# A change to a kernel

A Trainium2 kernel in raw Bass. Each change is traced through the code before it is run; then its result is given, and at the end why.

## The inputs

From the reference program:

~~~python
kernel_name = 'mk_xattn_ffn_d1_seqx_r8_16c7c4'
~~~

The reference program's inputs, by name, type and shape:

~~~text
x: float32 [4, 256, 256]
ctx_1024: float32 [4, 256, 128]
L0_xattn_in_proj_w: float32 [256, 128]
L0_xattn_conv_w: float32 [256, 1, 4]
L0_xattn_conv_b: float32 [256]
L0_xattn_x_proj_w: float32 [40, 256]
L0_xattn_dt_proj_w: float32 [256, 8]
L0_xattn_dt_proj_b: float32 [256]
L0_xattn_A_log: float32 [256, 16]
L0_xattn_D: float32 [256]
L0_ffn_gate_w: float32 [256, 16]
L0_ffn_expert_bias: float32 [16]
L0_ffn_shared_gate_w: float32 [256, 128]
L0_ffn_shared_up_w: float32 [256, 128]
L0_ffn_shared_down_w: float32 [128, 256]
L0_ffn_experts_gate_up: float32 [16, 256, 256]
L0_ffn_experts_down: float32 [16, 128, 256]
~~~

## The kernel

This version passes the check below. Parts that the changes do not touch are left out, as marked.

~~~python
from contextlib import ExitStack
import concourse.bass as bass
from concourse import mybir
import numpy as np
ALU = mybir.AluOpType
ACT = mybir.ActivationFunctionType
F32 = mybir.dt.float32
BF16 = mybir.dt.bfloat16
U32 = mybir.dt.uint32
AX_X = mybir.AxisListType.X
P = 128
LN2 = 0.6931471805599453
ATANH = (2.0000000012778267, 0.6666639578183403, 0.4002308285536912, 0.27970779753899433, 0.2818452560443701)
C4 = ATANH[4]
FACTORS = [(-r.real, r.imag ** 2) for r in np.roots(ATANH[::-1]) if r.imag > 0]
def block_kernel(nc, x, ctxT_in, inwT_in, taps_in, small_in, gu_in, dn_in, out):
    B, L, H = x.shape
    DM = ctxT_in.shape[0]
    K = taps_in.shape[1]
    E = gu_in.shape[1] - 1
    F = dn_in.shape[0]
    DI, NS, R = 256, 16, 8
    HB = DI // P
    LB = L // P
    NT = B * LB
    BH = 2
    TH = B // BH
    C = BH * L
    NBC = 2 * NS
    NPROJ = 3 * NBC + R
    TOPK = 2
    NJ = E + (TOPK * NT * P - E) // P
    SMALL = small_in.shape[1]
    assert C == 512 and DM == P and F == P and HB == 2 and LB == 2 and H == HB * P and NBC == 32
    EPS = 1e-5
    WARM = 24
    with ExitStack() as stack:
        def sb(name, shape, dt=F32):
            return stack.enter_context(nc.sbuf_tensor(name, shape, dt))
        def sem(name):
            return stack.enter_context(nc.semaphore(name))
        bank = [stack.enter_context(nc.psum_tensor(f"bank{i}", [P, 512], F32)) for i in range(8)]
        ctxT = sb("ctxT", [P, B, K - 1 + L])
        inwT = sb("inwT", [P, HB, P])
        cw_rep = sb("cw_rep", [P, HB, K, P])
# ... lines 46 to 49 left out
        def view(at, *dims):
            n = int(np.prod(dims))
            v = small[:, at:at + n]
            return v if len(dims) == 1 else v.rearrange(f"p (a b) -> p a b", a=dims[0])
        projT = view(0, HB, NPROJ)
        cb_sb, db_sb, d_sb = (view(HB * NPROJ + i * HB, HB) for i in range(3))
# ... lines 56 to 59 left out
        ident = sb("ident", [P, P])
# ... lines 61 to 63 left out
        soft_c = sb("soft_c", [P, 3])
# ... lines 65 to 68 left out
        u_sb, dt_sb, dtu_sb, zs_sb = (scan_in[:, i, :].rearrange("p (a h c) -> p a h c", a=TH, h=HB) for i in range(4))
        du_sb = sb("du_sb", [P, TH, HB, C])
# ... lines 71 to 73 left out
        soft = {n: sb(f"soft_{n}", [P, TH, HB, C]) for n in ("abs", "relu", "s", "t", "v")}
# ... lines 75 to 89 left out
        xh_dram = nc.dram_tensor("xh_dram", [NT * P, H], F32).ap()
        y_dram = nc.dram_tensor("y_dram", [NJ * P, H], F32).ap()
# ... lines 92 to 97 left out
        both = sb("both", [P, NT, E], BF16)
# ... lines 99 to 103 left out
        before = sb("before", [P, P], BF16)
# ... lines 105 to 149 left out
        rowsel_ready = sem("rowsel_ready")
        taps_ready = sem("taps_ready")
        conv_done = sem("conv_done")
        u_ready = sem("u_ready")
        proj_done = sem("proj_done")
        dl_copied = sem("dl_copied")
        split = sem("split")
        dtp_done = sem("dtp_done")
        soft_act = sem("soft_act")
        soft_consts = sem("soft_consts")
        soft_dve = sem("soft_dve")
        du_ready = sem("du_ready")
        dtu_ready = sem("dtu_ready")
        bn = sem("bn")
        var_ready = sem("var_ready")
        rstd_ready = sem("rstd_ready")
        nmr_ready = sem("nmr_ready")
        z_ready = sem("z_ready")
        a_exp = sem("a_exp")
        a_ready = sem("a_ready")
        decay_zeroed = sem("decay_zeroed")
        brep_made = sem("brep_made")
        brep_copied = sem("brep_copied")
        crep_made = sem("crep_made")
        decay_ready = sem("decay_ready")
        dbu_ready = sem("dbu_ready")
        scanned = sem("scanned")
        hc_ready = sem("hc_ready")
        summed = sem("summed")
        du_added = sem("du_added")
        yz_ready = sem("yz_ready")
        yz_T = sem("yz_T")
        x1_ready = sem("x1_ready")
        xh_ready = sem("xh_ready")
        xh_out = sem("xh_out")
        consts_e = sem("consts_e")
        counted = sem("counted")
        inverted = sem("inverted")
        tokens_ready = sem("tokens_ready")
# ... lines 189 to 214 left out
        hT_ready = sem("hT_ready")
        down_done = sem("down_done")
        o_base = sem("o_base")
        o_ready = sem("o_ready")
        conv_ps = [bank[4], bank[5], bank[6], bank[7]]
        proj_ps = [bank[0], bank[1]]
        dtp_ps = [bank[2], bank[3], bank[4], bank[5]]
        y_ps = [bank[0], bank[1]]
        b_ps, c_ps = bank[2], bank[3]
        decay_ps = [[bank[4], bank[5]], [bank[6], bank[7]]]
        yT_ps = [bank[0], bank[1], bank[2], bank[3]]
        def picked_row(k, t):
            return picked[k][:].rearrange("p a h c -> p (a h c)")[:, t * H:(t + 1) * H]
        def act_stage(th, i, h):
            return th * 8 * HB + (HB * i + h + 1 if i < 4 else 4 * HB + 4 * h + i - 3)
        def dve_stage(th, i, h):
            return th * 4 * HB + (h + 1 if i == 0 else HB + 3 * h + i)
        block = stack.enter_context(nc.Block())
        @block.sync
        def _(sp):
            sp.dma_start(ctxT[:], ctxT_in).then_inc(in_first, 16)
            sp.dma_start(cw_rep[:], taps_in.partition_broadcast(P)).then_inc(in_taps, 16)
            sp.dma_start(x_sb[:], x.rearrange("b (t p) d -> p b t d", p=P)).then_inc(in_x, 16)
            sp.dma_start(gu_sb[:], gu_in).then_inc(in_ffn, 16)
            sp.dma_start(dn_sb[:], dn_in).then_inc(in_ffn, 16)
            sp.wait_ge(xh_ready, NT)
            sp.dma_start(xh_dram.rearrange("(t p) d -> p t d", p=P), xh).then_inc(xh_out, 16)
            with sp.Fori(0, NJ) as j:
                sp.wait_ge(y_moved, j + 1)
                sp.dma_start(y_dram[bass.ds(j * P, P), :], rows[:, bass.ds(j, 1), :].rearrange("p a d -> p (a d)")).then_inc(y_out, 16)
# ... lines 245 to 249 left out
        def _(pool):
            nc.gpsimd.memset(ident[:], 0.0).then_inc(ident_zeroed, 1)
            nc.gpsimd.memset(minus_half[:], -0.5).then_inc(consts, 1)
            for i, c in enumerate((float(np.log(C4)), FACTORS[0][0], FACTORS[1][0])):
                nc.gpsimd.memset(soft_c[:, i:i + 1], c).then_inc(soft_consts, 1)
            pool.wait_ge(ident_zeroed, 1)
            nc.gpsimd.affine_select(out=ident[:], in_=ident[:], compare_op=ALU.not_equal, fill=1.0, base=0,
                                    pattern=[[-1, P]], channel_multiplier=1).then_inc(ident_ready, 1)
            nc.gpsimd.iota(expert_no[:], [[1, E]], base=0, channel_multiplier=0,
                           allow_small_or_imprecise_dtypes=True).then_inc(consts, 1)
            nc.gpsimd.iota(count_up[:], [[1, P]], base=0, channel_multiplier=0,
                           allow_small_or_imprecise_dtypes=True).then_inc(consts_e, 1)
            nc.gpsimd.iota(block_no[:], [[P, NT]], base=0, channel_multiplier=0,
                           allow_small_or_imprecise_dtypes=True).then_inc(consts_e, 1)
            nc.gpsimd.iota(row_no[:], [[0, 1]], base=0, channel_multiplier=1,
                           allow_small_or_imprecise_dtypes=True).then_inc(consts_e, 1)
            nc.gpsimd.iota(block_t[:], [[0, TOPK], [1, NT]], base=0, channel_multiplier=0,
                           allow_small_or_imprecise_dtypes=True).then_inc(consts_e, 1)
            nc.gpsimd.memset(zeros_e[:], 0.0).then_inc(consts_e, 1)
            nc.gpsimd.memset(ones[:], 1.0).then_inc(consts_e, 1)
# ... lines 270 to 276 left out
            for k in range(TH * HB):
                th, h = divmod(k, HB)
                pool.wait_ge(u_ready, k + 1)
                nc.gpsimd.tensor_scalar(du_sb[:, th, h, :], u_sb[:, th, h, :], d_sb[:, h:h + 1], 1.0,
                                        ALU.mult, ALU.mult).then_inc(du_ready, 1)
            def step_input(th):
                for h in range(HB):
                    pool.wait_ge(soft_dve, dve_stage(th, 3, h))
                    nc.gpsimd.tensor_tensor(dtu_sb[:, th, h, :], dt_sb[:, th, h, :], u_sb[:, th, h, :],
                                            ALU.mult).then_inc(dtu_ready, 1)
            def drive(th, j, q):
                pool.wait_ge(brep_copied, j + 1)
                for h in range(HB):
                    if not (isinstance(j, int) and j < 2):
                        pool.wait_ge(scanned, HB * j - 2 * HB + h + 1)
                    nc.gpsimd.tensor_tensor(dbu[:, q, h, :], dtu_sb[:, th, h, :], brep[:, q, :],
                                            ALU.mult).then_inc(dbu_ready, 1)
            for th in range(TH):
                step_input(th)
# ... lines 296 to 316 left out
        def _(act):
# ... lines 318 to 320 left out
            def make_u(k):
                th, h = divmod(k, HB)
                act.wait_ge(conv_done, k + 1)
                nc.scalar.activation(u_sb[:, th, h, :], conv_ps[k][:], ACT.Silu,
                                     bias=cb_sb[:, h:h + 1]).then_inc(u_ready, 1)
            def make_z(b):
                for h in range(HB):
                    t = b * HB + h
                    nc.scalar.activation(zs_sb[:, b // BH, h, (b % BH) * L:(b % BH + 1) * L], x_sb[:, b, h, :],
                                         ACT.Silu, bias=nmr[:, t:t + 1], scale=rstd[:, t:t + 1]).then_inc(z_ready, 1)
            act.wait_ge(in_small, 16)
            make_u(0)
            make_u(1)
            act.wait_ge(nmr_ready, 1)
            make_z(0)
            make_z(1)
            make_u(2)
            make_z(2)
            def soft_parts(th):
                return {n: [v[:, th, h, :] for h in range(HB)] for n, v in soft.items()}
            def softplus_parts(th):
                w = soft_parts(th)
                for h in range(HB):
                    act.wait_ge(dtp_done, th * HB + h + 1)
                    nc.scalar.activation(w["abs"][h], dtp_ps[th * HB + h][:], ACT.Abs,
                                         bias=db_sb[:, h:h + 1]).then_inc(soft_act, 1)
                for h in range(HB):
                    nc.scalar.activation(w["relu"][h], dtp_ps[th * HB + h][:], ACT.Relu,
                                         bias=db_sb[:, h:h + 1]).then_inc(soft_act, 1)
            def softplus_exps(th):
                w = soft_parts(th)
                for h in range(HB):
                    act.wait_ge(soft_act, act_stage(th, 0, h))
                    nc.scalar.activation(w["s"][h], w["abs"][h], ACT.Exp, scale=-1.0).then_inc(soft_act, 1)
                for h in range(HB):
                    act.wait_ge(soft_act, act_stage(th, 2, h))
                    nc.scalar.activation(w["t"][h], w["s"][h], ACT.Ln, bias=1.0, scale=0.5).then_inc(soft_act, 1)
                for h in range(HB):
                    act.wait_ge(soft_dve, dve_stage(th, 0, h))
                    nc.scalar.activation(w["s"][h], w["v"][h], ACT.Exp, scale=-1.0, bias=soft_c[:, 0:1]).then_inc(soft_act, 1)
                    act.wait_ge(soft_act, act_stage(th, 4, h))
                    nc.scalar.activation(w["t"][h], w["s"][h], ACT.Square, scale=1.0 / C4).then_inc(soft_act, 1)
                    act.wait_ge(soft_act, act_stage(th, 5, h))
                    nc.scalar.activation(w["abs"][h], w["t"][h], ACT.Square, bias=soft_c[:, 1:2]).then_inc(soft_act, 1)
                    nc.scalar.activation(w["v"][h], w["t"][h], ACT.Square, bias=soft_c[:, 2:3]).then_inc(soft_act, 1)
            softplus_parts(0)
            make_z(3)
            make_u(3)
            nc.scalar.preload_act_table_set("natural_log_exp_and_others")
            nc.scalar.activation(A_sb[:], al_sb, ACT.Exp).then_inc(a_exp, 1)
            act.wait_ge(soft_consts, 3)
            softplus_exps(0)
            softplus_parts(1)
            softplus_exps(1)
            def decay(th, n, j, q):
                first = isinstance(j, int) and j < 2
                act.wait_ge(brep_made, j + 1)
                if not first:
                    act.wait_ge(dbu_ready, HB * j - HB)
                nc.scalar.copy(brep[:, q, :], b_ps[:]).then_inc(brep_copied, 1)
                for h in range(HB):
                    if not first:
                        act.wait_ge(scanned, HB * j - 2 * HB + h + 1)
                    v = decay_ps[q][h][:].rearrange("p (b l) -> p b l", b=BH)[:, :, 1:]
                    d = dt_sb[:, th, h, :].rearrange("p (b l) -> p b l", b=BH)[:, :, 1:]
                    nc.scalar.activation(v, d, ACT.Exp, scale=A_sb[:, h, bass.ds(n, 1)]).then_inc(decay_ready, 1)
            act.wait_ge(a_ready, 1)
            act.wait_ge(decay_zeroed, 2 * HB)
            for th in range(TH):
                act.wait_ge(soft_dve, dve_stage(th, 3, HB - 1))
                for q in range(2):
                    decay(th, q, th * NS + q, q)
                with act.Fori(1, NS // 2) as m:
                    for q in range(2):
                        decay(th, m * 2 + q, m * 2 + (th * NS + q), q)
            nc.scalar.preload_act_table(ACT.Sigmoid)
            for i in range(4):
                act.wait_ge(xh_T, i + 1)
                nc.scalar.copy(xhT.rearrange("p k t q -> p (k t q)")[:, i * 512:(i + 1) * 512], bank[i][:]).then_inc(xh_c, 1)
            act.wait_ge(logits, 1)
            nc.scalar.activation(score[:].rearrange("p t e -> p (t e)"), bank[4][:, 0:NT * E], ACT.Sigmoid).then_inc(scored, 1)
            nc.scalar.preload_act_table(ACT.Silu)
            def gate(t):
                act.wait_ge(gu_made, t + 1)
                if t >= 2:
                    act.wait_ge(hm_ready, t - 1)
                nc.scalar.activation(sg[:, t % 2, :], bank[4 + t % 2][:, 0:F], ACT.Silu).then_inc(silu_done, 1)
            def move_hT(t):
                act.wait_ge(h_T, t + 1)
                if t >= 2:
                    act.wait_ge(down_done, t - 1)
                nc.scalar.copy(hT[:, t % 2, :], bank[6 + t % 2][:, 0:P]).then_inc(hT_ready, 1)
# ... lines 413 to 420 left out
            def expert_gate(j, q):
                act.wait_ge(egu_made, j + 1)
                if not (isinstance(j, int) and j < 2):
                    act.wait_ge(ehm_ready, j - 1)
                nc.scalar.activation(sg[:, q, :], bank[2 + q][:, 0:F], ACT.Silu).then_inc(esilu_done, 1)
            def expert_hT(j, q):
                act.wait_ge(eh_T, j + 1)
                if not (isinstance(j, int) and j < 2):
                    act.wait_ge(edown_done, j - 1)
                nc.scalar.copy(hT[:, q, :], bank[4 + q][:, 0:P]).then_inc(ehT_ready, 1)
            def expert_y(j, q):
                act.wait_ge(edown_done, j + 1)
                nc.scalar.copy(rows[:, bass.ds(j, 1), :].rearrange("p a d -> p (a d)"), bank[6 + q][:, 0:H]).then_inc(y_moved, 1)
# ... lines 434 to 448 left out
        def _(dve):
            dve.wait_ge(in_first, 32)
            dve.wait_ge(in_taps, 16)
            for h in range(HB):
                nc.vector.tensor_tensor(wkT[:, h, :, :], inwT[:, h, :].unsqueeze(1).to_broadcast([P, K, P]),
                                        cw_rep[:, h, :, :], ALU.mult).then_inc(taps_ready, 1)
            def stats(phase):
                for t in range(NT):
                    nc.vector.bn_stats(st6[:, t, :], x_sb[:, t // LB, t % LB, :]).then_inc(bn, 1)
                for t in range(NT):
                    dve.wait_ge(bn, phase * 2 * NT + t + 1)
                    nc.vector.bn_aggr(mv[:, t, :], st6[:, t, :]).then_inc(bn, 1)
                dve.wait_ge(bn, phase * 2 * NT + 2 * NT)
                nc.vector.tensor_scalar(ve[:], mv[:, :, 1], EPS, None, ALU.add).then_inc(var_ready, 1)
            dve.wait_ge(in_x, 16)
            stats(0)
            dve.wait_ge(ident_ready, 1)
            idn = [ident[0:3 * NBC, q * NBC:(q + 1) * NBC] for q in range(3)]
            nc.vector.tensor_tensor(rowsel1[:], idn[0], idn[1], ALU.add).then_inc(rowsel1_ready, 1)
            dve.wait_ge(rowsel1_ready, 1)
            nc.vector.tensor_tensor(rowsel1[:], rowsel1[:], idn[2], ALU.add).then_inc(rowsel1_ready, 1)
            dve.wait_ge(rstd_ready, 1)
            nc.vector.scalar_tensor_tensor(out=nmr[:], in0=mv[:, :, 0], scalar=-1.0, in1=rstd[:],
                                           op0=ALU.mult, op1=ALU.mult).then_inc(nmr_ready, 1)
            dve.wait_ge(rowsel1_ready, 2)
            nc.vector.tensor_copy(rowsel[:], rowsel1[:].unsqueeze(2).to_broadcast([3 * NBC, NBC, P])).then_inc(rowsel_ready, 1)
            def copy_dl(th):
                dve.wait_ge(proj_done, th + 1)
                nc.vector.tensor_copy(dl_sb[3 * NBC:NPROJ, th, :], proj_ps[th][3 * NBC:NPROJ, :]).then_inc(dl_copied, 1)
            def split_bc(th):
                X = proj_ps[th][0:3 * NBC, :]
                c = 5 * th
                nc.vector.tensor_copy(bc3[:, th, :], X).then_inc(split, 1)
                dve.wait_ge(split, c + 1)
                nc.vector.tensor_tensor(bc_res[:, th, :], X, bc3[:, th, :], ALU.subtract).then_inc(split, 1)
                dve.wait_ge(split, c + 2)
                for q in (1, 2):
                    rows = slice(q * NBC, (q + 1) * NBC)
                    nc.vector.tensor_copy(bc3[rows, th, :], bc_res[rows, th, :]).then_inc(split, 1)
                dve.wait_ge(split, c + 4)
                nc.vector.tensor_tensor(bc3[rows, th, :], bc_res[rows, th, :], bc3[rows, th, :],
                                        ALU.subtract).then_inc(split, 1)
            def softplus(th):
                w = {n: [v[:, th, h, :] for h in range(HB)] for n, v in soft.items()}
                for h in range(HB):
                    dve.wait_ge(soft_act, act_stage(th, 3, h))
                    nc.vector.scalar_tensor_tensor(out=w["v"][h], in0=w["abs"][h], scalar=LN2, in1=w["t"][h],
                                                   op0=ALU.add, op1=ALU.add).then_inc(soft_dve, 1)
                for h in range(HB):
                    dve.wait_ge(soft_act, act_stage(th, 7, h))
                    for i, (n, m, (_, d)) in enumerate((("v", "s", FACTORS[1]), ("abs", "v", FACTORS[0]))):
                        nc.vector.scalar_tensor_tensor(out=w["v"][h], in0=w[n][h], scalar=d, in1=w[m][h],
                                                       op0=ALU.add, op1=ALU.mult).then_inc(soft_dve, 1)
                        dve.wait_ge(soft_dve, dve_stage(th, i + 1, h))
                    nc.vector.tensor_tensor(dt_sb[:, th, h, :], w["v"][h], w["relu"][h], ALU.add).then_inc(soft_dve, 1)
            copy_dl(0)
            split_bc(0)
            copy_dl(1)
            dve.wait_ge(a_exp, 1)
            nc.vector.tensor_scalar(A_sb[:], A_sb[:], -1.0, None, ALU.mult).then_inc(a_ready, 1)
            softplus(0)
            split_bc(1)
            dve.wait_ge(u_ready, TH * HB)
            dve.wait_ge(soft_act, act_stage(1, 1, HB - 1))
            for q in range(2):
                for h in range(HB):
                    nc.vector.memset(decay_ps[q][h][:].rearrange("p (b l) -> p b l", b=BH)[:, :, 0:1],
                                     0.0).then_inc(decay_zeroed, 1)
            softplus(1)
            def scan(j, q):
                first = isinstance(j, int) and j < 2
                for h in range(HB):
                    dve.wait_ge(decay_ready, HB * j + h + 1)
                    dve.wait_ge(dbu_ready, HB * j + h + 1)
                    if not (isinstance(j, int) and j == 0):
                        dve.wait_ge(hc_ready, HB * j - HB + h + 1)
                    nc.vector.tensor_tensor_scan(hst[:, h, :], decay_ps[q][h][:], dbu[:, q, h, :], 0.0,
                                                 ALU.mult, ALU.add).then_inc(scanned, 1)
                dve.wait_ge(crep_made, j + 1)
                for h in range(HB):
                    dve.wait_ge(scanned, HB * j + h + 1)
                    if not first:
                        dve.wait_ge(summed, HB * j - 2 * HB + h + 1)
                    nc.vector.tensor_tensor(hc[:, q, h, :], hst[:, h, :], c_ps[:], ALU.mult).then_inc(hc_ready, 1)
            def gate_y(th):
                dve.wait_ge(z_ready, NT)
                dve.wait_ge(summed, HB * NS * (th + 1))
                for h in range(HB):
                    nc.vector.tensor_tensor(yz[:, th, h, :], y_ps[h][:], zs_sb[:, th, h, :], ALU.mult).then_inc(yz_ready, 1)
            for th in range(TH):
                scan(th * NS, 0)
                if th >= 1:
                    gate_y(th - 1)
                scan(th * NS + 1, 1)
                with dve.Fori(1, NS // 2) as m:
                    for q in range(2):
                        scan(m * 2 + (th * NS + q), q)
            gate_y(TH - 1)
            for b in range(B):
                dve.wait_ge(yz_T, b + 1)
                xv = x_sb[:, b, :, :]
                nc.vector.tensor_tensor(xv, yT_ps[b][:].rearrange("p (t d) -> p t d", t=LB), xv, ALU.add).then_inc(x1_ready, 1)
            dve.wait_ge(x1_ready, B)
            stats(1)
            dve.wait_ge(rstd_ready, 2)
            for t in range(NT):
                nc.vector.tensor_scalar(xh[:, t, :], x_sb[:, t // LB, t % LB, :], mv[:, t, 0:1], rstd[:, t:t + 1],
                                        ALU.subtract, ALU.mult).then_inc(xh_ready, 1)
            step = [0]
            def link(ins):
                step[0] += 1
                ins.then_inc(route, 1)
                dve.wait_ge(route, step[0])
            def shared(t):
                dve.wait_ge(silu_done, t + 1)
                if t >= 2:
                    dve.wait_ge(h_T, t - 1)
                nc.vector.tensor_tensor(hm[:, t % 2, :], bank[4 + t % 2][:, F:2 * F], sg[:, t % 2, :],
                                        ALU.mult).then_inc(hm_ready, 1)
            dve.wait_ge(scored, 1)
            link(nc.vector.tensor_tensor(biased[:], score[:], bias_sb.unsqueeze(1).to_broadcast([P, NT, E]), ALU.add))
# ... lines 570 to 582 left out
            dve.wait_ge(route, step[0])
            nc.vector.tensor_tensor(both[:], chosen[:, 0], chosen[:, 1], ALU.add).then_inc(both_ready, 1)
            shared(0)
            flat = chosen[:].rearrange("p k t e -> p k (t e)")
# ... lines 587 to 639 left out
            def move_rows(j, q):
                dve.wait_ge(rows_T, j + 1)
                if not (isinstance(j, int) and j < 2):
                    dve.wait_ge(egu_made, j - 1)
                nc.vector.tensor_copy(rowsT[:, q, :, :], bank[q][:, 0:H].rearrange("p (k s) -> p k s", k=HB)).then_inc(rowsT_ready, 1)
            def expert_gated(j, q):
                dve.wait_ge(esilu_done, j + 1)
                if not (isinstance(j, int) and j < 2):
                    dve.wait_ge(eh_T, j - 1)
                nc.vector.tensor_tensor(hm[:, q, :], bank[2 + q][:, F:2 * F], sg[:, q, :], ALU.mult).then_inc(ehm_ready, 1)
            move_rows(0, 0)
            for j in range(2):
# ... lines 652 to 659 left out
            for t in range(NT):
                dve.wait_ge(picked_in[t], 16 * TOPK)
                nc.vector.scalar_tensor_tensor(out=o_sb[:, t, :], in0=picked_row(0, t), scalar=weight[:, 0, t:t + 1],
                                               in1=o_sb[:, t, :], op0=ALU.mult, op1=ALU.add).then_inc(first_added, 1)
                dve.wait_ge(first_added, t + 1)
                nc.vector.scalar_tensor_tensor(out=o_sb[:, t, :], in0=picked_row(1, t), scalar=weight[:, 1, t:t + 1],
                                               in1=o_sb[:, t, :], op0=ALU.mult, op1=ALU.add).then_inc(o_ready, 1)
        @block.tensor
        def _(pe):
            def conv(k):
                th, h = divmod(k, HB)
                pe.wait_ge(taps_ready, h + 1)
                for i in range(K):
                    last = nc.tensor.matmul(conv_ps[k][:], wkT[:, h, i, :], ctxT[:, th * BH:(th + 1) * BH, i:i + L],
                                            start=(i == 0), stop=(i == K - 1))
                last.then_inc(conv_done, 1)
            def proj(th):
                pe.wait_ge(u_ready, (th + 1) * HB)
                for h in range(HB):
                    last = nc.tensor.matmul(proj_ps[th][0:NPROJ, :], projT[:, h, :], u_sb[:, th, h, :],
                                            start=(h == 0), stop=(h == HB - 1))
                last.then_inc(proj_done, 1)
            def steps(th):
                pe.wait_ge(dl_copied, th + 1)
                for h in range(HB):
                    nc.tensor.matmul(dtp_ps[th * HB + h][:], dpT[:, h, :], dl_sb[3 * NBC:NPROJ, th, :],
                                     start=True, stop=True).then_inc(dtp_done, 1)
            pe.wait_ge(ident_ready, 1)
            for _ in range(WARM):
                nc.tensor.matmul(dtp_ps[0][:, 0:P], ident[:], ident[:], start=True, stop=True)
            pe.wait_ge(in_first, 32)
            conv(0)
            conv(1)
            pe.wait_ge(in_small, 16)
            proj(0)
            conv(2)
            steps(0)
            conv(3)
            proj(1)
            steps(1)
            def spread_b(th, n, j):
                if not (isinstance(j, int) and j == 0):
                    pe.wait_ge(brep_copied, j)
                nc.tensor.matmul(b_ps[:], sel(n), bc3[:, th, :], start=True, stop=True).then_inc(brep_made, 1)
            def spread_c(th, n, j):
                if not (isinstance(j, int) and j == 0):
                    pe.wait_ge(hc_ready, HB * j)
                nc.tensor.matmul(c_ps[:], sel(n + NS), bc3[:, th, :], start=True, stop=True).then_inc(crep_made, 1)
            def sel(m):
                return rowsel[:, m, :] if isinstance(m, int) else \
                    rowsel[:].rearrange("r n q -> r (n q)")[:, bass.ds(m * P, P)]
            def add_state(j, q, opens=False):
                for h in range(HB):
                    nc.tensor.matmul(y_ps[h][:], ident[:], hc[:, q, h, :], start=opens, stop=False,
                                     skip_group_check=True).then_inc(summed, 1)
            def add_du(th):
                pe.wait_ge(du_ready, HB * (th + 1))
                for h in range(HB):
                    last = nc.tensor.matmul(y_ps[h][:], ident[:], du_sb[:, th, h, :], start=False, stop=False,
                                            skip_group_check=True)
                last.then_inc(du_added, 1)
            pe.wait_ge(rowsel_ready, 1)
            pe.wait_ge(split, 5)
            pe.wait_ge(soft_act, act_stage(0, 1, HB - 1))
            spread_b(0, 0, 0)
            for th in range(TH):
                j0 = th * NS
                spread_b(th, 1, j0 + 1)
                spread_c(th, 0, j0)
                if th >= 1:
                    add_state(j0 - 1, 1)
                spread_b(th, 2, j0 + 2)
                spread_c(th, 1, j0 + 1)
                if th >= 1:
                    pe.wait_ge(yz_ready, HB * th)
                else:
                    pe.wait_ge(split, 5 * TH)
                add_state(j0, 0, opens=True)
                add_du(th)
                with pe.Fori(1, NS // 2 - 1) as m:
# ... lines 740 to 750 left out
                add_state(j0 + NS - 2, 0)
            pe.wait_ge(hc_ready, TH * NS * HB)
            add_state(TH * NS - 1, 1)
            pe.wait_ge(yz_ready, HB * TH)
            for b in range(B):
                th, i = divmod(b, BH)
                for t in range(LB):
                    for h in range(HB):
                        last = nc.tensor.transpose(yT_ps[b][:, t * H + h * P:t * H + (h + 1) * P],
                                                   yz[:, th, h, i * L + t * P:i * L + (t + 1) * P], ident[:])
                last.then_inc(yz_T, 1)
            for k in range(HB):
                for t in range(NT):
# ... lines 764 to 767 left out
                    if t % 4 == 3:
                        last.then_inc(xh_T, 1)
            pe.wait_ge(xh_c, 4)
            for t in range(NT):
                for k in range(HB):
                    last = nc.tensor.matmul(bank[4][:, t * E:(t + 1) * E], xhT[:, k, t, :], gatew_sb[:, k, :],
                                            start=(k == 0), stop=(k == HB - 1))
            last.then_inc(logits, 1)
            for t in range(NT):
                nc.tensor.matmul(bank[t // 2][:, (t % 2) * H:(t % 2 + 1) * H], ident[:], x_sb[:, t // LB, t % LB, :],
                                 start=(t % 2 == 0), stop=False, skip_group_check=True)
            pe.wait_ge(in_ffn, 32)
            def gate_up(t):
                if t >= 2:
                    pe.wait_ge(hm_ready, t - 1)
                for k in range(HB):
                    last = nc.tensor.matmul(bank[4 + t % 2][:, 0:2 * F], xhT[:, k, t, :], gu_sb[:, 0, k, :],
                                            start=(k == 0), stop=(k == HB - 1))
                last.then_inc(gu_made, 1)
            def turn(t):
                pe.wait_ge(hm_ready, t + 1)
                if t >= 2:
                    pe.wait_ge(hT_ready, t - 1)
                nc.tensor.transpose(bank[6 + t % 2][:, 0:P], hm[:, t % 2, :], ident[:]).then_inc(h_T, 1)
            def down(t):
                pe.wait_ge(hT_ready, t + 1)
                nc.tensor.matmul(bank[t // 2][:, (t % 2) * H:(t % 2 + 1) * H], hT[:, t % 2, :], dn_sb[:, 0, :],
                                 start=False, stop=True, skip_group_check=True).then_inc(down_done, 1)
            def count():
                pe.wait_ge(both_ready, 1)
# ... lines 798 to 801 left out
                for t in range(NT):
# ... lines 803 to 806 left out
                    last = nc.tensor.matmul(at[:, NT * E:NT * E + E], ones[:], both[:, t, :],
                                            start=False, stop=(t == NT - 1), skip_group_check=True)
                last.then_inc(counted, 1)
            def invert():
                pe.wait_ge(base_ready, 1)
                for i in range(TOPK * NT):
                    k, t = divmod(i, NT)
                    last = nc.tensor.matmul(bank[7][:, 256:256 + 64], place[:, k, t, :],
                                            token_of[:, k, t, :, :].rearrange("p c j -> p (c j)"),
                                            start=(i == 0), stop=(i == TOPK * NT - 1))
                last.then_inc(inverted, 1)
            pe.wait_ge(scored, 1)
            gate_up(0)
# ... lines 820 to 849 left out
            def shift_experts(j):
                nc.tensor.reg_mov(before_last, last_one)
                nc.tensor.reg_mov(last_one, current)
                nc.tensor.reg_mov(current, upcoming)
            def load_upcoming(j):
                nc.tensor.reg_load(upcoming, expert_u[0:1, bass.ds(j, 1)])
            def turn_rows(j, q, g, n):
                pe.wait_ge(gathered[g], n)
                if not (isinstance(j, int) and j < 2):
                    pe.wait_ge(rowsT_ready, j - 1)
                for k in range(HB):
                    last = nc.tensor.transpose(bank[q][:, k * P:(k + 1) * P],
                                               ring[:, g, k * P:(k + 1) * P], ident[:])
                last.then_inc(rows_T, 1)
            def expert_gate_up(j, q):
                e = nc.tensor.snap(current, min_val=1, max_val=E)
                pe.wait_ge(rowsT_ready, j + 1)
                if not (isinstance(j, int) and j < 2):
                    pe.wait_ge(ehm_ready, j - 1)
                for k in range(HB):
                    last = nc.tensor.matmul(bank[2 + q][:, 0:2 * F], rowsT[:, q, k, :],
                                            gu_sb[:].rearrange("p e k f -> p (e k f)")[:, bass.ds(e * (HB * 2 * F) + k * 2 * F, 2 * F)],
                                            start=(k == 0), stop=(k == HB - 1))
                last.then_inc(egu_made, 1)
            def expert_turn(j, q):
                pe.wait_ge(ehm_ready, j + 1)
                if not (isinstance(j, int) and j < 2):
                    pe.wait_ge(ehT_ready, j - 1)
                nc.tensor.transpose(bank[4 + q][:, 0:P], hm[:, q, :], ident[:]).then_inc(eh_T, 1)
            def expert_down(j, q):
                e = nc.tensor.snap(before_last, min_val=1, max_val=E)
                pe.wait_ge(ehT_ready, j + 1)
                if not (isinstance(j, int) and j < 2):
                    pe.wait_ge(y_moved, j - 1)
                nc.tensor.matmul(bank[6 + q][:, 0:H], hT[:, q, :],
                                 dn_sb[:].rearrange("p e f -> p (e f)")[:, bass.ds(e * H, H)],
                                 start=True, stop=True).then_inc(edown_done, 1)
            def step(j, i, n):
                shift_experts(j)
                if not isinstance(j, int) or j < NJ:
                    expert_gate_up(j, i % 2)
                    load_upcoming(j + 1)
                if not isinstance(j, int) or j + 1 < NJ:
                    turn_rows(j + 1, (i + 1) % 2, (i + 1) % 4, n)
                if not isinstance(j, int) or 1 <= j < NJ + 1:
                    expert_turn(j - 1, (i - 1) % 2)
                if not isinstance(j, int) or j >= 2:
                    expert_down(j - 2, i % 2)
# ... lines 898 to 908 left out
def lay_out(i):
    P = 128
    def blocks(a):
        return np.ascontiguousarray(a.reshape(2, P, -1).transpose(1, 0, 2))
    ctx, w_in, conv_w = i["ctx_1024"], i["L0_xattn_in_proj_w"], i["L0_xattn_conv_w"]
    B, L, DM = ctx.shape
    DI, _, K = conv_w.shape
# ... lines 916 to 920 left out
    R = dp.shape[1]
# ... lines 922 to 929 left out
    F = i["L0_ffn_shared_gate_w"].shape[1]
# ... lines 931 to 936 left out
def kernel(**inputs):
# ... lines 938 to 941 left out
    for name, a in lay_out({k: np.asarray(v) for k, v in inputs.items()}).items():
        a = np.ascontiguousarray(a)
        arrays[f"in_{name}_dram"] = a
        args.append(nc.dram_tensor(f"in_{name}_dram", a.shape, mybir.dt.from_np(a.dtype), kind="ExternalInput").ap())
    args.append(nc.dram_tensor("out_0_dram", inputs["x"].shape, F32, kind="ExternalOutput").ap())
# ... lines 947 to 950 left out
~~~

## The check

Each version is built for the chip and then run in the instruction-level simulator with its race detector on. The run must end, and the outputs must be finite and agree with the reference within bounds. A version can fail by a data race, a semaphore race, a deadlock, NaN or inf, wrong values, a read of memory that it has not written, or a refusal by the build. The simulator fills memory that was never written with NaN and refuses most reads of bytes that still belong to an earlier tile.

## Change 1, to the kernel above

~~~diff
--- before.py
+++ after.py
@@ -33,7 +33,8 @@
     SMALL = small_in.shape[1]
     assert C == 512 and DM == P and F == P and HB == 2 and LB == 2 and H == HB * P and NBC == 32
     EPS = 1e-5
-    WARM = 24
+    HEAD = (6, 2)
+    WARM = (14, 10)
     with ExitStack() as stack:
         def sb(name, shape, dt=F32):
             return stack.enter_context(nc.sbuf_tensor(name, shape, dt))
@@ -156,6 +157,8 @@
         split = sem("split")
         dtp_done = sem("dtp_done")
         soft_act = sem("soft_act")
+        abs_ready = sem("abs_ready")
+        relu_ready = sem("relu_ready")
         soft_consts = sem("soft_consts")
         soft_dve = sem("soft_dve")
         du_ready = sem("du_ready")
@@ -176,7 +179,6 @@
         scanned = sem("scanned")
         hc_ready = sem("hc_ready")
         summed = sem("summed")
-        du_added = sem("du_added")
         yz_ready = sem("yz_ready")
         yz_T = sem("yz_T")
         x1_ready = sem("x1_ready")
@@ -221,12 +223,12 @@
         dtp_ps = [bank[2], bank[3], bank[4], bank[5]]
         y_ps = [bank[0], bank[1]]
         b_ps, c_ps = bank[2], bank[3]
-        decay_ps = [[bank[4], bank[5]], [bank[6], bank[7]]]
+        decay_ps = [[bank[6], bank[7]], [bank[4], bank[5]]]
         yT_ps = [bank[0], bank[1], bank[2], bank[3]]
         def picked_row(k, t):
             return picked[k][:].rearrange("p a h c -> p (a h c)")[:, t * H:(t + 1) * H]
         def act_stage(th, i, h):
-            return th * 8 * HB + (HB * i + h + 1 if i < 4 else 4 * HB + 4 * h + i - 3)
+            return th * 6 * HB + (HB * i + h + 1 if i < 2 else 2 * HB + 4 * h + i - 1)
         def dve_stage(th, i, h):
             return th * 4 * HB + (h + 1 if i == 0 else HB + 3 * h + i)
         block = stack.enter_context(nc.Block())
@@ -336,61 +338,68 @@
             make_z(1)
             make_u(2)
             make_z(2)
-            def soft_parts(th):
-                return {n: [v[:, th, h, :] for h in range(HB)] for n, v in soft.items()}
-            def softplus_parts(th):
-                w = soft_parts(th)
-                for h in range(HB):
-                    act.wait_ge(dtp_done, th * HB + h + 1)
-                    nc.scalar.activation(w["abs"][h], dtp_ps[th * HB + h][:], ACT.Abs,
-                                         bias=db_sb[:, h:h + 1]).then_inc(soft_act, 1)
-                for h in range(HB):
-                    nc.scalar.activation(w["relu"][h], dtp_ps[th * HB + h][:], ACT.Relu,
-                                         bias=db_sb[:, h:h + 1]).then_inc(soft_act, 1)
-            def softplus_exps(th):
-                w = soft_parts(th)
-                for h in range(HB):
-                    act.wait_ge(soft_act, act_stage(th, 0, h))
-                    nc.scalar.activation(w["s"][h], w["abs"][h], ACT.Exp, scale=-1.0).then_inc(soft_act, 1)
-                for h in range(HB):
-                    act.wait_ge(soft_act, act_stage(th, 2, h))
-                    nc.scalar.activation(w["t"][h], w["s"][h], ACT.Ln, bias=1.0, scale=0.5).then_inc(soft_act, 1)
-                for h in range(HB):
-                    act.wait_ge(soft_dve, dve_stage(th, 0, h))
-                    nc.scalar.activation(w["s"][h], w["v"][h], ACT.Exp, scale=-1.0, bias=soft_c[:, 0:1]).then_inc(soft_act, 1)
-                    act.wait_ge(soft_act, act_stage(th, 4, h))
-                    nc.scalar.activation(w["t"][h], w["s"][h], ACT.Square, scale=1.0 / C4).then_inc(soft_act, 1)
-                    act.wait_ge(soft_act, act_stage(th, 5, h))
-                    nc.scalar.activation(w["abs"][h], w["t"][h], ACT.Square, bias=soft_c[:, 1:2]).then_inc(soft_act, 1)
-                    nc.scalar.activation(w["v"][h], w["t"][h], ACT.Square, bias=soft_c[:, 2:3]).then_inc(soft_act, 1)
-            softplus_parts(0)
             make_z(3)
             make_u(3)
             nc.scalar.preload_act_table_set("natural_log_exp_and_others")
             nc.scalar.activation(A_sb[:], al_sb, ACT.Exp).then_inc(a_exp, 1)
+            def absolute(th):
+                for h in range(HB):
+                    act.wait_ge(dtp_done, HB * th + h + 1)
+                    nc.scalar.activation(soft["abs"][:, th, h, :], dtp_ps[th * HB + h][:], ACT.Abs,
+                                         bias=db_sb[:, h:h + 1]).then_inc(abs_ready, 1)
+            def first_exps(th):
+                for h in range(HB):
+                    act.wait_ge(abs_ready, HB * th + h + 1)
+                    nc.scalar.activation(soft["s"][:, th, h, :], soft["abs"][:, th, h, :], ACT.Exp,
+                                         scale=-1.0).then_inc(soft_act, 1)
+                for h in range(HB):
+                    act.wait_ge(soft_act, act_stage(th, 0, h))
+                    nc.scalar.activation(soft["t"][:, th, h, :], soft["s"][:, th, h, :], ACT.Ln,
+                                         bias=1.0, scale=0.5).then_inc(soft_act, 1)
+            def second_exps(th, h):
+                w = {n: v[:, th, h, :] for n, v in soft.items()}
+                act.wait_ge(soft_dve, dve_stage(th, 0, h))
+                nc.scalar.activation(w["s"], w["v"], ACT.Exp, scale=-1.0, bias=soft_c[:, 0:1]).then_inc(soft_act, 1)
+                act.wait_ge(soft_act, act_stage(th, 2, h))
+                nc.scalar.activation(w["t"], w["s"], ACT.Square, scale=1.0 / C4).then_inc(soft_act, 1)
+                act.wait_ge(soft_act, act_stage(th, 3, h))
+                nc.scalar.activation(w["abs"], w["t"], ACT.Square, bias=soft_c[:, 1:2]).then_inc(soft_act, 1)
+                nc.scalar.activation(w["v"], w["t"], ACT.Square, bias=soft_c[:, 2:3]).then_inc(soft_act, 1)
             act.wait_ge(soft_consts, 3)
-            softplus_exps(0)
-            softplus_parts(1)
-            softplus_exps(1)
+            absolute(0)
+            first_exps(0)
+            for h in range(HB):
+                second_exps(0, h)
             def decay(th, n, j, q):
                 first = isinstance(j, int) and j < 2
                 act.wait_ge(brep_made, j + 1)
                 if not first:
                     act.wait_ge(dbu_ready, HB * j - HB)
                 nc.scalar.copy(brep[:, q, :], b_ps[:]).then_inc(brep_copied, 1)
+                if first:
+                    act.wait_ge(decay_zeroed, HB * (q + 1))
                 for h in range(HB):
                     if not first:
                         act.wait_ge(scanned, HB * j - 2 * HB + h + 1)
+                    elif j == 0:
+                        act.wait_ge(soft_dve, dve_stage(0, 3, h))
                     v = decay_ps[q][h][:].rearrange("p (b l) -> p b l", b=BH)[:, :, 1:]
                     d = dt_sb[:, th, h, :].rearrange("p (b l) -> p b l", b=BH)[:, :, 1:]
                     nc.scalar.activation(v, d, ACT.Exp, scale=A_sb[:, h, bass.ds(n, 1)]).then_inc(decay_ready, 1)
             act.wait_ge(a_ready, 1)
-            act.wait_ge(decay_zeroed, 2 * HB)
             for th in range(TH):
-                act.wait_ge(soft_dve, dve_stage(th, 3, HB - 1))
-                for q in range(2):
-                    decay(th, q, th * NS + q, q)
-                with act.Fori(1, NS // 2) as m:
+                if th >= 1:
+                    act.wait_ge(soft_dve, dve_stage(th, 3, HB - 1))
+                head = HEAD[th]
+                for n in range(head):
+                    decay(th, n, th * NS + n, n % 2)
+                    if th == 0 and n == 0:
+                        absolute(1)
+                    if th == 0 and n == 1:
+                        first_exps(1)
+                    if th == 0 and n in (3, 5):
+                        second_exps(1, (n - 3) // 2)
+                with act.Fori(head // 2, NS // 2) as m:
                     for q in range(2):
                         decay(th, m * 2 + q, m * 2 + (th * NS + q), q)
             nc.scalar.preload_act_table(ACT.Sigmoid)
@@ -488,33 +497,42 @@
                 dve.wait_ge(split, c + 4)
                 nc.vector.tensor_tensor(bc3[rows, th, :], bc_res[rows, th, :], bc3[rows, th, :],
                                         ALU.subtract).then_inc(split, 1)
-            def softplus(th):
-                w = {n: [v[:, th, h, :] for h in range(HB)] for n, v in soft.items()}
-                for h in range(HB):
-                    dve.wait_ge(soft_act, act_stage(th, 3, h))
-                    nc.vector.scalar_tensor_tensor(out=w["v"][h], in0=w["abs"][h], scalar=LN2, in1=w["t"][h],
-                                                   op0=ALU.add, op1=ALU.add).then_inc(soft_dve, 1)
-                for h in range(HB):
-                    dve.wait_ge(soft_act, act_stage(th, 7, h))
-                    for i, (n, m, (_, d)) in enumerate((("v", "s", FACTORS[1]), ("abs", "v", FACTORS[0]))):
-                        nc.vector.scalar_tensor_tensor(out=w["v"][h], in0=w[n][h], scalar=d, in1=w[m][h],
-                                                       op0=ALU.add, op1=ALU.mult).then_inc(soft_dve, 1)
-                        dve.wait_ge(soft_dve, dve_stage(th, i + 1, h))
-                    nc.vector.tensor_tensor(dt_sb[:, th, h, :], w["v"][h], w["relu"][h], ALU.add).then_inc(soft_dve, 1)
+            def relu(th):
+                for h in range(HB):
+                    dve.wait_ge(dtp_done, HB * th + h + 1)
+                    nc.vector.tensor_scalar(soft["relu"][:, th, h, :], dtp_ps[th * HB + h][:], db_sb[:, h:h + 1], 0.0,
+                                            ALU.add, ALU.max).then_inc(relu_ready, 1)
+            def exponents(th):
+                for h in range(HB):
+                    dve.wait_ge(soft_act, act_stage(th, 1, h))
+                    nc.vector.scalar_tensor_tensor(out=soft["v"][:, th, h, :], in0=soft["abs"][:, th, h, :], scalar=LN2,
+                                                   in1=soft["t"][:, th, h, :], op0=ALU.add, op1=ALU.add).then_inc(soft_dve, 1)
+            def step_size(th, h):
+                w = {n: v[:, th, h, :] for n, v in soft.items()}
+                dve.wait_ge(soft_act, act_stage(th, 5, h))
+                for i, (n, m, (_, d)) in enumerate((("v", "s", FACTORS[1]), ("abs", "v", FACTORS[0]))):
+                    nc.vector.scalar_tensor_tensor(out=w["v"], in0=w[n], scalar=d, in1=w[m],
+                                                   op0=ALU.add, op1=ALU.mult).then_inc(soft_dve, 1)
+                    dve.wait_ge(soft_dve, dve_stage(th, i + 1, h))
+                dve.wait_ge(relu_ready, HB * th + h + 1)
+                nc.vector.tensor_tensor(dt_sb[:, th, h, :], w["v"], w["relu"], ALU.add).then_inc(soft_dve, 1)
+            def zero_decays(q):
+                for h in range(HB):
+                    nc.vector.memset(decay_ps[q][h][:].rearrange("p (b l) -> p b l", b=BH)[:, :, 0:1],
+                                     0.0).then_inc(decay_zeroed, 1)
             copy_dl(0)
             split_bc(0)
+            relu(0)
+            dve.wait_ge(u_ready, TH * HB)
+            zero_decays(0)
             copy_dl(1)
             dve.wait_ge(a_exp, 1)
             nc.vector.tensor_scalar(A_sb[:], A_sb[:], -1.0, None, ALU.mult).then_inc(a_ready, 1)
-            softplus(0)
+            exponents(0)
             split_bc(1)
-            dve.wait_ge(u_ready, TH * HB)
-            dve.wait_ge(soft_act, act_stage(1, 1, HB - 1))
-            for q in range(2):
-                for h in range(HB):
-                    nc.vector.memset(decay_ps[q][h][:].rearrange("p (b l) -> p b l", b=BH)[:, :, 0:1],
-                                     0.0).then_inc(decay_zeroed, 1)
-            softplus(1)
+            step_size(0, 0)
+            step_size(0, 1)
+            relu(1)
             def scan(j, q):
                 first = isinstance(j, int) and j < 2
                 for h in range(HB):
@@ -537,10 +555,19 @@
                     nc.vector.tensor_tensor(yz[:, th, h, :], y_ps[h][:], zs_sb[:, th, h, :], ALU.mult).then_inc(yz_ready, 1)
             for th in range(TH):
                 scan(th * NS, 0)
+                if th == 0:
+                    dve.wait_ge(relu_ready, HB * TH)
+                    dve.wait_ge(abs_ready, HB * TH)
+                    zero_decays(1)
                 if th >= 1:
                     gate_y(th - 1)
-                scan(th * NS + 1, 1)
-                with dve.Fori(1, NS // 2) as m:
+                for n in range(1, HEAD[th]):
+                    scan(th * NS + n, n % 2)
+                    if th == 0 and n == 1:
+                        exponents(1)
+                    if th == 0 and n in (3, 5):
+                        step_size(1, (n - 3) // 2)
+                with dve.Fori(HEAD[th] // 2, NS // 2) as m:
                     for q in range(2):
                         scan(m * 2 + (th * NS + q), q)
             gate_y(TH - 1)
@@ -685,16 +712,16 @@
                     nc.tensor.matmul(dtp_ps[th * HB + h][:], dpT[:, h, :], dl_sb[3 * NBC:NPROJ, th, :],
                                      start=True, stop=True).then_inc(dtp_done, 1)
             pe.wait_ge(ident_ready, 1)
-            for _ in range(WARM):
-                nc.tensor.matmul(dtp_ps[0][:, 0:P], ident[:], ident[:], start=True, stop=True)
+            for _ in range(WARM[0]):
+                nc.tensor.matmul(c_ps[:, 0:P], ident[:], ident[:], start=True, stop=True)
             pe.wait_ge(in_first, 32)
             conv(0)
             conv(1)
+            conv(2)
             pe.wait_ge(in_small, 16)
             proj(0)
-            conv(2)
+            conv(3)
             steps(0)
-            conv(3)
             proj(1)
             steps(1)
             def spread_b(th, n, j):
@@ -715,13 +742,15 @@
             def add_du(th):
                 pe.wait_ge(du_ready, HB * (th + 1))
                 for h in range(HB):
-                    last = nc.tensor.matmul(y_ps[h][:], ident[:], du_sb[:, th, h, :], start=False, stop=False,
-                                            skip_group_check=True)
-                last.then_inc(du_added, 1)
+                    nc.tensor.matmul(y_ps[h][:], ident[:], du_sb[:, th, h, :], start=False, stop=False,
+                                     skip_group_check=True)
             pe.wait_ge(rowsel_ready, 1)
             pe.wait_ge(split, 5)
-            pe.wait_ge(soft_act, act_stage(0, 1, HB - 1))
+            pe.wait_ge(relu_ready, HB)
+            pe.wait_ge(abs_ready, HB)
             spread_b(0, 0, 0)
+            for _ in range(WARM[1]):
+                nc.tensor.matmul(c_ps[:, 0:P], ident[:], ident[:], start=True, stop=True)
             for th in range(TH):
                 j0 = th * NS
                 spread_b(th, 1, j0 + 1)
~~~

### Trace

1. Hunks in order.
- `WARM` becomes `(14, 10)` and `HEAD = (6, 2)` is new.
- Semaphores `abs_ready` and `relu_ready` are added; `du_added` is removed.
- `decay_ps` swaps pairs: q=0 uses banks 6,7 and q=1 uses banks 4,5.
- `act_stage` now counts 6*HB=12 per half instead of 16.
- ACT: softplus is split into `absolute`, `first_exps` and `second_exps`, and the second half is interleaved with decays 0..5. The `decay_zeroed` wait moves into `decay`.
- DVE: `relu`, `exponents`, `step_size` and `zero_decays` replace `softplus` and the memset block; scans 1..5 are unrolled.
- PE: warm matmuls target bank 3, conv(2) and conv(3) move, `add_du` loses its increment, and the gate before `spread_b(0, 0, 0)` changes.

2. PE bank reuse at the start. Warm writes bank 3 before any other user. conv(0..2) write banks 4,5,6, then proj(0) writes bank 0 after u_ready 2, and conv(3) writes bank 7. `conv_done` still rises in k order, so `make_u(2)` at 3 and `make_u(3)` at 4 match. steps(0) writes banks 2,3. steps(1) writes banks 4,5, whose conv results `make_u(0)` and `make_u(1)` read; proj(1) has already waited for u_ready 4. That order holds.

3. Can the front end lock up? DVE `relu(0)` needs dtp_done 2. PE reaches it after proj(0), conv(3) and `dl_copied` 1, which `copy_dl(0)` gives earlier on DVE. DVE then waits for u_ready 4, which needs make_u(3), conv_done 4 and nmr_ready 1, all produced earlier. `copy_dl(1)` needs proj(1), which needs u_ready 4. `a_exp` follows make_u(3) on ACT. No cycle.

4. `act_stage`, th=0. `first_exps` gives Exp 1,2 and Ln 3,4; the formula gives stage(0,0,h)=1,2 and stage(0,1,h)=3,4. `second_exps` h=0 gives 5,6,7,8; the formula 4+4h+i-1 gives 5 for i=2, 6 for i=3 and 8 for i=5. h=1 gives 9..12. With th=1 the base is 12: 13..16, 17..20, 21..24. Agreement throughout.

5. `dve_stage`: `exponents(0)` gives 1,2; `step_size(0,0)` gives 3,4,5; `step_size(0,1)` gives 6,7,8. For th=1 these are 9,10; 11,12,13; 14,15,16. Each wait reads a counter fed by one engine in its order, so no foreign increment can meet it.

6. Softplus buffers. `second_exps` overwrites `s`, which Ln read. It waits for soft_dve stage 0, and `exponents` had waited for that Ln. `t` and `abs` were read by `exponents`, covered by the same wait. `v` is overwritten after soft_act stage 3, which follows the Exp that read `v`; its Square also needs `t` complete. In `step_size`, `relu_ready` HB*th+h+1 guards `relu`. Each read-after-write on one engine has its own wait.

7. New operand check: `relu` is a VectorE tensor_scalar with one PSUM fp32 input, a `[P,1]` SBUF pointer `db_sb`, an immediate 0.0, and an SBUF output. That is legal. `db_sb` arrives under `in_small`, for which DVE shows no direct wait, but dtp_done comes from PE after `pe.wait_ge(in_small, 16)`.

8. Bank 2 and 3 reuse: `spread_b(0,0,0)` overwrites bank 2 and the ten warm matmuls overwrite bank 3. Readers are `absolute(0)` and `relu(0)`. PE waits for `relu_ready` 2 and `abs_ready` 2 first. `spread_c(0,0,0)` later has start=True on the same engine, so the warm values vanish.

9. Decay zero columns. Banks 6,7: `make_u(2)` and `make_u(3)` read them, and DVE waits for u_ready 4 before `zero_decays(0)`. Banks 4,5: readers are `relu(1)` and `absolute(1)`, and DVE waits for relu_ready 4 and abs_ready 4 before `zero_decays(1)`. ACT writes columns 1: only after decay_zeroed 2 for q=0 and 4 for q=1. `v` skips column 0 of each 256 block, so the zeros survive to j=31.

10. Is there a cycle around j=0 and j=1? ACT decay 0 needs brep_made 1, decay_zeroed 2 and soft_dve 5,8, all issued before DVE's scan 0. ACT then runs `absolute(1)`, needing dtp_done 3,4 from steps(1), before spread_b on PE. DVE scan 0 needs decay_ready 2, dbu_ready 2 and crep_made 1; spread_c(0,0,0) needs brep_copied 1. DVE then obtains abs_ready 4 and zeroes. ACT decay 1 copies brep before waiting for decay_zeroed 4, and spread_b j=2 needs brep_copied 2. It progresses.

11. Interleaving n=1..5. ACT after decay 1 runs `first_exps(1)`; DVE after scan 1 waits for soft_act 15,16. ACT decay 2 needs scanned 1,2; decay 3 needs scanned 3,4 from scan 1. `second_exps(1,0)` needs soft_dve 9, issued after scan 1. DVE after scan 3 needs soft_act 20, given right after decay 3. Decay 4 needs scanned 5,6; decay 5 needs 7,8, which scan 3 raised before `step_size(1,0)`. `second_exps(1,1)` needs 10, and DVE after scan 5 needs 24. All satisfiable.

12. Loop handover: `Fori(3, 8)` gives j=6..15 for th=0. For th=1, j=16 and 17 are unrolled and `Fori(1, 8)` gives 18..31. ACT and DVE agree. At th=1 ACT waits for soft_dve 16, the final `dt_sb` write; Pool's `step_input(1)` waits for 13 and 16.

13. PE `add_state(0, 0, opens=True)` overwrites banks 0,1 after split 10, and `spread_c(0,1,1)` had waited for hc_ready 2. `add_du` has no increment now, but `gate_y` waits for `summed` 32*(th+1), whose last increment is a later matmul. The Trainium skill's TensorE page says matmuls complete in program order. No printed line waits on `du_added`.

14. Do ACT and DVE share a bank unordered? `absolute(th)` and `relu(th)` both read `dtp_ps` after the same `dtp_done`, with nothing between them. The skill's PSUM page counts simultaneous reads of one bank by two engines as a collision. Both accesses are reads, so no value depends on their order. For th=0, ACT first has make_u(3), a table load and the A exp while DVE can take its turn. For th=1, relu h=0 starts about as decay 0 h=1 starts, so abs h=0 comes roughly one op later on bank 4 while DVE moves to bank 5. A small overlap cannot be excluded, so this stays an open risk.

15. Left-out lines hide possible aliases of the `soft` buffers (now live through j=5) and the PE loop body; nothing printed shows a clash.

16. Weighing: every write hazard, count and wait closes. The riskiest new access is the unordered read pair on banks 2..5; its reuse is closed by `dve.wait_ge(abs_ready, HB * TH)` and `pe.wait_ge(relu_ready, HB)`, while a detector strict on two readers would report a bank conflict. The forecast is a pass, with a bank-conflict race as the main alternative.

Verdict before the run: it passes the check (chance of passing: 72 in 100).

### Result

The version failed with a data race.

~~~text
PsumBankConflict: PSUM bank conflict (core 0): Activation READ(bank2) and the earlier DVE READ(bank2) both use PSUM bank 2, partitions 0-31, and nothing orders them: the earlier instruction is DVE instruction #30 and engine Activation is only synchronized with DVE instructions through #24.
Prior Instruction I-836 : DVE TensorScalarPtr wait:S[dtp_done]>=1 out=[dt.float32@soft_relu_set:[[2048, 128], [1, 512]]] in=[dt.float32@bank2_set:[[512, 128], [1, 512]], dt.float32@small_set+210:[[550, 128], [1, 1]], 0] op0=AluOpType.add reverse0=False op1=AluOpType.max reverse1=False apply_transpose=False is_tensor_scalar_addr=False is_scalar_tensor_tensor=False is_tensor_tensor_scan=False negate_second_output=False  update:S[relu_ready]++1
Current Instruction I-429 : ACT Activation wait:S[dtp_done]>=1 out=[dt.float32@soft_abs_set:[[2048, 128], [1, 512]]] in=[dt.float32@bank2_set:[[512, 128], [1, 512]], dt.float32@small_set+210:[[550, 128], [1, 1]], 1, 0] func=ActivationFunctionType.Abs  update:S[abs_ready]++1
~~~

## Trying a fix

Step 14 found this: DVE's read with `update:S[relu_ready]` and Activation's with `update:S[abs_ready]` share bank 2, each behind only `dtp_done` 1. `absolute` must wait for the matching `relu_ready`; for th=1, `relu(1)` already stands beside decay 0, ahead of `absolute(1)`.

~~~diff
--- before.py
+++ after.py
@@ -346,4 +346,5 @@
                 for h in range(HB):
                     act.wait_ge(dtp_done, HB * th + h + 1)
+                    act.wait_ge(relu_ready, HB * th + h + 1)
                     nc.scalar.activation(soft["abs"][:, th, h, :], dtp_ps[th * HB + h][:], ACT.Abs,
                                          bias=db_sb[:, h:h + 1]).then_inc(abs_ready, 1)
~~~

Each of the four reads by ACT now follows DVE's read of the same bank, on banks 2 to 5. The new edge closes no cycle: `relu(0)` needs nothing from `absolute(0)`, and `relu(1)` follows `step_size(0, 1)`, whose `soft_act` 12 comes before decay 0. Counts stay 2 and 4, and no space is added. What could remain is a second conflict hidden by this one, in left-out lines or the swapped `decay_ps` banks; none shows in the printed code. Chance of passing: 88 in 100.

The patched version passed the check.

The run confirms that DVE before ACT on each of banks 2 to 5 removes the race and closes no cycle; the patched version was not run on a chip. The added wait in `absolute` cures the fault and orders no more than each pair of reads needs. It gives up the overlap of ACT's and DVE's reads of one bank. The printed code shows no other place to mend.

## Why change 1 failed

The rule comes from the message and the Trainium skill's PSUM page: two engines on one bank in the same quadrant of 32 partitions need an order between them, reads against reads included. A wait by each reader for the PE write orders each after the write, but not the readers with each other.

The earlier passing kernel did both reads on ACT, so no second engine was involved.

On a chip, such reads overlapping in time raise `PSUM_COLLISION` and mostly return wrong data, by that page. Whether these would overlap is not run.

The trace in hindsight. Step 14 went wrong. It found the exact pair, but concluded "Both accesses are reads, so no value depends on their order" and left it "an open risk". The page that step names says colliding readers mostly get wrong data, so the premise was false.

It then weighed the race by estimated timing: ACT having `make_u(3)`, a table load and the A exp first. The code orders nothing there, since the first wait by ACT on a later DVE result is in `second_exps`, after `absolute(0)`. No schedule supplies the missing order, so the check objects whatever the timing.

The waits that step 16 quotes, together with `pe.wait_ge(abs_ready, HB)` from step 8 and DVE's wait for relu_ready 4 from step 9, close the reuse of the banks, but they protect only later writes and do not order the two reads. It even names the bank conflict as the alternative; its forecast of a pass rests on step 14's false premise. The counts in steps 4, 5, 10 and 11 hold when recounted. The th=1 pair in step 14 is the same fault on banks 4 and 5, and the patched version orders it through the same added wait.

To carry over. When a change moves one of two PSUM reads to another engine, check for a wait between the two readers themselves. A shared wait on the producer does not order them, and two engines' reads of one bank in the same quadrant still conflict.
